# A change to a kernel

A Trainium2 kernel in raw Bass. Each change is traced through the code before it is run; then its result is given, and at the end why.

## The inputs

From the reference program:

~~~python
kernel_name = 'mk_prb_d1_jaxref_r4_e9b5a7'
_drawn_inputs = setup_inputs
def setup_inputs(seed: int=0):
    np.random.seed(seed)
    _w = jnp.asarray
    def _L0_attn_setup():
        import jax, jax.numpy as jnp
        import numpy as np
        D_MODEL = 256
        N_HEAD = 16
        SEQ = 512
        BATCH = 2
        key = jax.random.key(seed)
        x = jax.random.normal(key, (BATCH, SEQ, D_MODEL), dtype=jnp.float32)
        return {'x': x}
    _L0_attn_in = _L0_attn_setup()
    def _L0_ffn_setup():
        import jax, jax.numpy as jnp
        import numpy as np
        LORA_DIM = 16
        LORA_TOKEN_INDEX = 1
        B, S, D, H = (4, 512, 256, 1024)
        key = jax.random.key(seed)
        ks = jax.random.split(key, 6)
        x = jax.random.normal(ks[0], (B, S, D), dtype=jnp.float32)
        W1 = jax.random.normal(ks[1], (H, D), dtype=jnp.float32) * 0.02
        b1 = jnp.zeros((H,), dtype=jnp.float32)
        W2 = jax.random.normal(ks[2], (D, H), dtype=jnp.float32) * 0.02
        b2 = jnp.zeros((D,), dtype=jnp.float32)
        scale = jnp.asarray(0.001, dtype=jnp.float32)
        return {'x': x, 'W1': W1, 'b1': b1, 'W2': W2, 'b2': b2, 'scale': scale}
    _L0_ffn_in = _L0_ffn_setup()
    _d = {'L0_attn_x': _L0_attn_in['x'], 'L0_ffn_W1': _L0_ffn_in['W1'], 'L0_ffn_b1': _L0_ffn_in['b1'], 'L0_ffn_W2': _L0_ffn_in['W2'], 'L0_ffn_b2': _L0_ffn_in['b2'], 'L0_ffn_scale': _L0_ffn_in['scale']}
    _x0 = _d['L0_attn_x']
    _d['L0_attn_x'] = jax.random.normal(jax.random.fold_in(jax.random.key(seed), 1), (8, 1024, 256), dtype=_x0.dtype)
    del _x0
    return _d
def setup_inputs(seed=0):
    import zlib
    import numpy as np
    out = dict(_drawn_inputs(seed))
    spreads = {'L0_ffn_b1': (0.0, 0.313), 'L0_ffn_b2': (0.0, 0.1)}
    factors = {}
    for name, (base, spread) in spreads.items():
        noise = np.random.default_rng([zlib.crc32(name.encode()), seed]).standard_normal(out[name].shape)
        drawn = base * np.exp(spread * noise) if base else spread * noise
        out[name] = jnp.asarray(drawn.astype(out[name].dtype))
    for name, factor in factors.items():
        out[name] = (out[name] * factor).astype(out[name].dtype)
    return out
~~~

## The kernel

This version passes the check below.

~~~python
from contextlib import ExitStack
import concourse.bass as bass
from concourse import mybir
FP32 = mybir.dt.float32
FP32R = mybir.dt.float32r
FP16 = mybir.dt.float16
I32 = mybir.dt.int32
ALU = mybir.AluOpType
ACT = mybir.ActivationFunctionType
B, S, D, HID = 8, 1024, 256, 1024
P = 128
HEADS, HD = 16, 16
NT = S // P
DT = D // P
MT = HID // P
BANK = 512
GH = 4
GROUPS = HEADS // GH
VW = 32
QSCALE = 1024.0
EXP_SCALE = HD ** -0.5 / QSCALE ** 2
EPS = 1e-5
CHUNK = 512
TB = CHUNK // P
NLORA = 4
HEAD_ROWS = 4 * HD
SLOTS = [
    [(0, 0, 512)],
    [(1, 128, 384), (3, 384, 128)],
    [(0, 512, 512)],
    [(2, 256, 256), (6, 768, 256)],
    [(1, 512, 512)],
    [(4, 512, 512)],
    [(2, 512, 512)],
    [(5, 640, 384), (7, 896, 128)],
    [(3, 512, 512)],
]
NS = len(SLOTS)
HALF_DONE = (3, NS - 1)
SEQ = NS * GROUPS
ALL = B * SEQ
RING = 3
assert all(sum(n for _, _, n in segs) == BANK for segs in SLOTS)
assert sum(n for segs in SLOTS for _, _, n in segs) == sum(S - P * kb for kb in range(NT))
def columns(i):
    at = 0
    for kb, q0, n in SLOTS[i]:
        yield kb, q0, n, at, q0 == kb * P
        at += n
DIAG = [sum(c[4] for c in columns(i)) for i in range(NS)]
def masks_before(slot):
    return slot // NS * sum(DIAG) + sum(DIAG[:slot % NS])
PAIRS = SEQ // 2
BETWEEN = {
    2: [("ffn2", 0, 0, 0, 12, 0)],
    11: [("ffn2", 1, 0, 0, 12, 0)],
}
BEHIND = {
    0: [("ffn2", 1, 3, 12, 24, 1)],
    1: [("ffn1", 0)],
    2: [("ffn2", 0, 0, 12, 24, 0)],
    3: [("ffn2", 0, 1, 0, 12, 0)],
    4: [("ffn2", 0, 1, 12, 24, 0)],
    5: [("ffn2", 0, 2, 0, 8, 0), ("xn", 0)],
    6: [("ffn2", 0, 2, 8, 16, 0), ("xn", 1)],
    7: [("ffn2", 0, 2, 16, 24, 0), ("xn", 2)],
    8: [("ffn2", 0, 3, 0, 12, 0)],
    9: [("ffn2", 0, 3, 12, 24, 0)],
    10: [("xn", 3), ("ffn1", 1)],
    11: [("ffn2", 1, 0, 12, 24, 0)],
    12: [("ffn2", 1, 1, 0, 12, 0)],
    13: [("ffn2", 1, 1, 12, 24, 0)],
    14: [("ffn2", 1, 2, 0, 8, 0)],
    15: [("ffn2", 1, 2, 8, 16, 0)],
    16: [("ffn2", 1, 2, 16, 24, 0)],
    17: [("ffn2", 1, 3, 0, 12, 0)],
}
FFN2_PASSES = 3 * MT
LN_STATS, LN_RSTD, LN_APPLY, ADD_B2 = 2, 3, (3, 4), (7, 9)
SCALE_ODD, ADD_M1, SPLIT_XT, SPLIT_M1, ADD_M2, COPY_V, SPLIT_M2 = 10, 10, 11, 12, 15, 16, 0
ADD_O = ((17, 0), (2, 1))
PIECES = 4
XT_USES = 4
EARLY = 2
def work_of(table, b, p):
    for what, *arg in table.get(p, ()):
        before = arg.pop() if what == "ffn2" else 0
        if what == "ffn2" and 0 <= b - before or what != "ffn2" and b < B and (what != "xn" or b + 1 < B):
            if b - before < B:
                yield what, b - before + (what == "xn"), *arg
def _uses():
    pieces = [("xn", 0, u) for u in range(XT_USES)]
    for b in range(B + 1):
        for p in range(PAIRS if b < B else 1):
            for what, *key in (*work_of(BETWEEN, b, p), *work_of(BEHIND, b, p)):
                pieces += [(what, *key, m) for m in range(MT)] if what == "ffn1" else [(what, *key)]
    bank, had, end = {}, [0, 0], {}
    for what, *key in pieces:
        piece = (what, *key[:3])
        if piece not in bank:
            first_use = what == "xn" and key[0] == 0
            at = key[2] % 2 if what == "ffn1" else key[1] % 2 if first_use else int(what == "xn")
            bank[piece] = at, had[at]
            had[at] += 1
        if what != "ffn2" or key[4] == FFN2_PASSES:
            end[piece] = len(end)
    return {piece: (*bank[piece], end[piece]) for piece in bank}
USE = _uses()
assert len(USE) == XT_USES * B + B * (2 * MT + 2 * TB)
STACK_DMAS = 1 + GH // 2
STORE_DMAS = 3
def attention_ffn(nc, x, w1t, w2t, b1, b2, scale, out):
    ctx = ExitStack()
    with ctx:
        def sb(name, shape, dt=FP32):
            return ctx.enter_context(nc.sbuf_tensor(name, shape, dt))
        def pb(name, shape):
            return ctx.enter_context(nc.psum_tensor(name, shape, FP32))
        def sem(name):
            return ctx.enter_context(nc.semaphore(name))
        k_dram = nc.dram_tensor("k_dram", [B, HEADS, HD, 2, S], FP16, kind="Internal").ap()
        q_dram = nc.dram_tensor("q_dram", [B, HEADS, HD, 2, 2, S], FP16, kind="Internal").ap()
        o_dram = nc.dram_tensor("o_dram", [B, S, D], FP32, kind="Internal").ap()
        even_dram = nc.dram_tensor("even_dram", [B, 2 * NLORA, D], FP32, kind="Internal").ap()
        q_stack = sb("q_stack", [P, 2, 2, S], FP16)
        k_stack = sb("k_stack", [P, 2, 2, S], FP16)
        probs = sb("probs", [P, RING, GH, BANK])
        v_ones = sb("v_ones", [P, NT, HEADS, VW])
        xn = sb("xn", [P, NT, D])
        xt_w2 = sb("xt_w2", [P, DT * S])
        xt = xt_w2[:, :].rearrange("p (t s) -> p t s", t=DT)
        w2 = xt_w2[:, :].rearrange("p (t o) -> p t o", t=MT)
        w1 = sb("w1", [P, DT, HID])
        xt_hi = sb("xt_hi", [P, DT, S], FP32R)
        xt_lo = sb("xt_lo", [P, DT, S], FP32R)
        xt_pair = sb("xt_pair", [P, 2, DT, S], FP16)
        w1_hi = sb("w1_hi", [P, DT, HID], FP32R)
        w1_lo = sb("w1_lo", [P, DT, HID], FP32R)
        w2_hi = sb("w2_hi", [P, MT, D], FP32R)
        w2_lo = sb("w2_lo", [P, MT, D], FP32R)
        gelu = sb("gelu", [P, 2, CHUNK])
        g_hi = sb("g_hi", [P, MT, CHUNK], FP32R)
        g_lo = sb("g_lo", [P, MT, CHUNK], FP32R)
        even = sb("even", [P, 2 * NLORA, D])
        odd = sb("odd", [P, DT, 2 * NLORA])
        acc = sb("acc", [P, 2, NT, D])
        o_sb = sb("o_sb", [P, BANK])
        rden = sb("rden", [P, BANK // VW, 1])
        o_norm = sb("o_norm", [P, 2, BANK // VW, HD])
        o_tok = sb("o_tok", [P, TB, D])
        stats = sb("stats", [P, NT, 6])
        mean_var = sb("mean_var", [P, NT, 2])
        var_eps = sb("var_eps", [P, NT, 1])
        rstd = sb("rstd", [P, NT, 1])
        newton = sb("newton", [P, NT, 1])
        ident = sb("ident", [P, P])
        b1_sb = sb("b1_sb", [P, MT])
        b2_sb = sb("b2_sb", [P, D])
        scale_sb = sb("scale_sb", [P, 1])
        scores = pb("scores", [P, 2, 2 * BANK])
        o_ps = pb("o_ps", [P, 2, BANK])
        work = pb("work", [P, 2, BANK])
        consts_in, b1_in = sem("consts_in"), sem("b1_in")
        ident_zero, ident_made, v_ones_made = sem("ident_zero"), sem("ident_made"), sem("v_ones_made")
        x_in = [sem("x_in0"), sem("x_in1")]
        acc_in, w1_in, w2_in = sem("acc_in"), sem("w1_in"), sem("w2_in")
        stacks_in = [sem("stacks_in0"), sem("stacks_in1")]
        even_out, even_in, out_stored = sem("even_out"), sem("even_in"), sem("out_stored")
        group0_out, xn_half_ready = sem("group0_out"), sem("xn_half_ready")
        pair_out = [sem(f"pair_out{t}") for t in range(DT)]
        scores_ready, exp_done, masked, pv_done = sem("scores_ready"), sem("exp_done"), sem("masked"), sem("pv_done")
        o_evac = [sem("o_evac0"), sem("o_evac1")]
        o_normed, o_in = sem("o_normed"), sem("o_in")
        o_stored = [sem("o_stored0"), sem("o_stored1")]
        work_ready = sem("work_ready")
        work_free = [sem("work_free0"), sem("work_free1")]
        g_split, m2_added, gelu_early = sem("g_split"), sem("m2_added"), sem("gelu_early")
        w1_ready, w2_ready = sem("w1_ready"), sem("w2_ready")
        xn_ready, pair_ready, xt_split, v_ready = sem("xn_ready"), sem("pair_ready"), sem("xt_split"), sem("v_ready")
        acc_done, last_ready = sem("acc_done"), sem("last_ready")
        chain = sem("chain")
        block = ctx.enter_context(nc.Block())
        @block.sync
        def _(sp):
            def load_x(b):
                for half in range(2):
                    blocks = slice(NT // 2 * half, NT // 2 * (half + 1))
                    sp.dma_start(xn[:, blocks, :], x[b, :, :].rearrange("(t p) d -> p t d", p=P)[:, blocks, :])\
                      .then_inc(x_in[half], 16)
            def load_acc(b):
                sp.dma_start(acc[:, b % 2, :, :], x[b, :, :].rearrange("(t p) d -> p t d", p=P)).then_inc(acc_in, 16)
            def store_acc(b, half):
                blocks = slice(TB * half, TB * (half + 1))
                sp.wait_ge(acc_done, 2 * b + half + 1)
                sp.dma_start(out[b, :, :].rearrange("(t p) d -> p t d", p=P)[:, blocks, :], acc[:, b % 2, blocks, :])\
                  .then_inc(out_stored, 16)
            def load_w1():
                sp.dma_start(w1[:, :, :], w1t.rearrange("(t p) h -> p t h", p=P)).then_inc(w1_in, 16)
            def load_w2():
                sp.dma_start(w2, w2t.rearrange("(t p) o -> p t o", p=P)).then_inc(w2_in, 16)
            def store_even(b):
                sp.dma_start(even_dram[b, :, :], xn[1:1 + 4 * NLORA:2, 0, :]).then_inc(even_out, 16)
            def load_even(b):
                sp.wait_ge(even_out, 16 * b + 16)
                sp.dma_start(even[:, :, :], even_dram[b, :, :].partition_broadcast(P)).then_inc(even_in, 16)
            def store_heads(b, first, count, done):
                t, row = first * HD // P, first * HD % P
                heads, rows = slice(first, first + count), slice(row, row + count * HD)
                sp.dma_start(k_dram[b, heads, :, :, :].rearrange("h c a s -> (h c) a s"),
                             xt_pair[rows, :, t, :]).then_inc(done, 16)
                for part in range(2):
                    sp.dma_start(q_dram[b, heads, :, :, part, :].rearrange("h c a s -> (h c) a s"),
                                 xt_pair[rows, part, t, :].unsqueeze(1).broadcast_to([count * HD, 2, S]))\
                      .then_inc(done, 16)
            def load_stacks(b, g):
                sp.dma_start(q_stack[:, g % 2, :, :],
                             q_dram[b, GH * g:GH * (g + 1), :, :, :, :].rearrange("(u h) c a e s -> (h c a e) u s", h=2))\
                  .then_inc(stacks_in[g % 2], 16)
                for u in range(GH // 2):
                    first = GH * g + 2 * u
                    sp.dma_start(k_stack[:, g % 2, u, :],
                                 k_dram[b, first:first + 2, :, :, :].rearrange("h c a s -> (h c a) s").unsqueeze(1)
                                 .broadcast_to([HEAD_ROWS, 2, S])).then_inc(stacks_in[g % 2], 16)
            def store_o(b, g, half):
                sp.wait_ge(o_normed, 2 * (GROUPS * b + g) + half + 1)
                for j in range(GH):
                    col = HD * (GH * g + j)
                    sp.dma_start(o_dram[b, BANK * half:BANK * (half + 1), col:col + HD].rearrange("(a r) d -> r a d", r=VW),
                                 o_norm[VW * j:VW * (j + 1), half, :, :]).then_inc(o_stored[half], 16)
            def load_o(b, half):
                last = (b, half) == (B - 1, 1)
                cols = D - GH * HD if last else D
                sp.wait_ge(o_stored[half], 16 * GH * (GROUPS * (b + 1) - last))
                if b or half:
                    sp.wait_ge(acc_done, 2 * b + half)
                sp.dma_start(o_tok[:, :, 0:cols], o_dram[b, BANK * half:BANK * (half + 1), 0:cols]
                             .rearrange("(t p) d -> p t d", p=P)).then_inc(o_in, 16)
            def scored(slots):
                sp.wait_ge(scores_ready, 2 * slots)
            load_x(0)
            sp.dma_start(scale_sb[:, :], scale.partition_broadcast(P)).then_inc(consts_in, 16)
            sp.dma_start(b2_sb[:, :], b2.partition_broadcast(P)).then_inc(consts_in, 16)
            sp.dma_start(b1_sb[:, :], b1).then_inc(b1_in, 16)
            load_w1()
            sp.wait_ge(xn_ready, 1)
            store_even(0)
            sp.wait_ge(pair_ready, 1)
            store_heads(0, 0, GH, group0_out)
            sp.wait_ge(group0_out, 16 * STORE_DMAS)
            load_stacks(0, 0)
            load_even(0)
            sp.wait_ge(xt_split, 1)
            load_w2()
            load_acc(0)
            store_heads(0, GH, GH, pair_out[0])
            for t in range(1, DT):
                sp.wait_ge(pair_ready, t + 1)
                store_heads(0, HEADS // DT * t, HEADS // DT, pair_out[t])
            for t in range(DT):
                sp.wait_ge(pair_out[t], 16 * STORE_DMAS)
            load_stacks(0, 1)
            for b in range(B):
                more = b + 1 < B
                if more:
                    sp.wait_ge(v_ready, GROUPS * (b + 1))
                    load_x(b + 1)
                    sp.wait_ge(w1_ready, b + 1)
                    load_w1()
                if b:
                    store_o(b - 1, GROUPS - 1, 1)
                    load_o(b - 1, 1)
                store_o(b, 0, 0)
                if b:
                    store_acc(b - 1, 1)
                scored(SEQ * b + NS)
                load_stacks(b, 2)
                if more:
                    if b:
                        sp.wait_ge(out_stored, 32 * b)
                    load_acc(b + 1)
                    sp.wait_ge(xn_ready, b + 2)
                    store_even(b + 1)
                    sp.wait_ge(m2_added, b + 1)
                    load_even(b + 1)
                store_o(b, 0, 1)
                store_o(b, 1, 0)
                if more:
                    sp.wait_ge(pair_ready, DT * (b + 1) + 1)
                    store_heads(b + 1, 0, HEADS // DT, pair_out[0])
                scored(SEQ * b + 2 * NS)
                load_stacks(b, 3)
                store_o(b, 1, 1)
                if more:
                    sp.wait_ge(pair_ready, DT * (b + 1) + 2)
                    store_heads(b + 1, HEADS // DT, HEADS // DT, pair_out[1])
                store_o(b, 2, 0)
                if more:
                    sp.wait_ge(xt_split, b + 2)
                    load_w2()
                    for t in range(DT):
                        sp.wait_ge(pair_out[t], 16 * STORE_DMAS * (b + 2))
                    scored(SEQ * b + 3 * NS)
                    load_stacks(b + 1, 0)
                store_o(b, 2, 1)
                store_o(b, 3, 0)
                load_o(b, 0)
                if more:
                    scored(SEQ * (b + 1))
                    load_stacks(b + 1, 1)
                store_acc(b, 0)
            load_o(B - 1, 1)
            store_acc(B - 1, 1)
            sp.wait_ge(out_stored, 32 * B)
        @block.gpsimd
        def _(pool):
            pool.memset(ident[:, :], 0.0).then_inc(ident_zero, 1)
            pool.memset(v_ones[:, :, :, HD:HD + 1], 1.0)
            pool.memset(v_ones[:, :, :, HD + 1:VW], 0.0).then_inc(v_ones_made, 1)
            pool.wait_ge(ident_zero, 1)
            pool.affine_select(out=ident[:, :], in_=ident[:, :], compare_op=ALU.not_equal, fill=1.0, base=0,
                               pattern=[[-1, P]], channel_multiplier=1).then_inc(ident_made, 1)
            for slot in range(ALL):
                if not DIAG[slot % NS]:
                    continue
                pool.wait_ge(exp_done, 2 * slot + 2)
                for _, _, _, at, diagonal in columns(slot % NS):
                    if diagonal:
                        blk = probs[:, slot % RING, :, at:at + P]
                        pool.affine_select(out=blk, in_=blk, compare_op=ALU.is_ge, fill=0.0, base=0,
                                           pattern=[[0, GH], [1, P]], channel_multiplier=-1).then_inc(masked, 1)
        @block.scalar
        def _(act):
            def exps(slot):
                for half in range(2):
                    act.wait_ge(scores_ready, 2 * slot + half + 1)
                    act.activation(probs[:, slot % RING, 2 * half:2 * half + 2, :].rearrange("p h q -> p (h q)"),
                                   scores[:, half, :], ACT.Exp, scale=EXP_SCALE).then_inc(exp_done, 1)
            def gelus(b, c):
                for m in range(MT):
                    bank, had, end = USE["ffn1", b, c, m]
                    done = MT * (2 * b + c) + m
                    if m < EARLY:
                        act.wait_ge(work_free[bank], had + 1)
                        act.activation(gelu[:, m % 2, :], gelu[:, m % 2, :], ACT.Gelu,
                                       bias=b1_sb[:, m:m + 1]).then_inc(gelu_early, 1)
                        continue
                    act.wait_ge(work_ready, end + 1)
                    act.wait_ge(g_split, done - 1)
                    act.activation(gelu[:, m % 2, :], work[:, bank, :], ACT.Gelu,
                                   bias=b1_sb[:, m:m + 1]).then_inc(work_free[bank], 1)
            exps(0)
            exps(1)
            act.wait_ge(b1_in, 16)
            for b in range(B):
                for p in range(PAIRS):
                    slot = SEQ * b + 2 * p
                    for ahead in (slot + 2, slot + 3):
                        if ahead < ALL:
                            exps(ahead)
                    for what, of, *arg in work_of(BEHIND, b, p):
                        if what == "ffn1":
                            gelus(of, *arg)
        @block.tensor
        def _(pe):
            def bank_for(*piece):
                bank, had, _ = USE[piece]
                if had:
                    pe.wait_ge(work_free[bank], had)
                return bank
            def scores_of(slot):
                b, g, i = slot // SEQ, slot // NS % GROUPS, slot % NS
                if i == 0:
                    pe.wait_ge(stacks_in[g % 2], 16 * STACK_DMAS * (2 * b + g // 2 + 1))
                for half in range(2):
                    if 2 * slot + half >= 2:
                        pe.wait_ge(exp_done, 2 * slot + half - 1)
                    for kb, q0, n, at, _ in columns(i):
                        for h in range(2):
                            rows = slice(HEAD_ROWS * h, HEAD_ROWS * (h + 1))
                            last = pe.matmul(scores[:, half, h * BANK + at:h * BANK + at + n],
                                             k_stack[rows, g % 2, half, kb * P:(kb + 1) * P],
                                             q_stack[rows, g % 2, half, q0:q0 + n], start=at == 0, stop=True,
                                             skip_group_check=True)
                    last.then_inc(scores_ready, 1)
            def times_v(slot):
                b, g, i = slot // SEQ, slot // NS % GROUPS, slot % NS
                if i == 0:
                    pe.wait_ge(v_ready, GROUPS * b + g + 1)
                pe.wait_ge(exp_done, 2 * slot + 2)
                masks = masks_before(slot)
                for kb, q0, n, at, diagonal in columns(i):
                    half = q0 // BANK
                    if diagonal:
                        masks += 1
                        pe.wait_ge(masked, masks)
                    if kb == 0 and slot >= NS:
                        pe.wait_ge(o_evac[half], GROUPS * b + g)
                    for j in range(GH):
                        last = pe.matmul(o_ps[VW * j:VW * (j + 1), half, q0 % BANK:q0 % BANK + n],
                                         v_ones[:, kb, GH * g + j, :], probs[:, slot % RING, j, at:at + n],
                                         start=kb == 0, stop=True, skip_group_check=True)
                last.then_inc(pv_done, 1)
            def ffn1(b, c):
                tok = slice(CHUNK * c, CHUNK * (c + 1))
                if c == 0:
                    pe.wait_ge(w1_ready, b + 1)
                    pe.wait_ge(xt_split, b + 1)
                for m in range(MT):
                    hid = slice(P * m, P * (m + 1))
                    bank = bank_for("ffn1", b, c, m)
                    passes = [(w, xx, t) for t in range(DT) for w, xx in ((w1_hi, xt_hi), (w1_hi, xt_lo), (w1_lo, xt_hi))]
                    for n, (w, xx, t) in enumerate(passes):
                        last = pe.matmul(work[:, bank, :], w[:, t, hid], xx[:, t, tok],
                                         start=n == 0, stop=n == len(passes) - 1)
                    last.then_inc(work_ready, 1)
            def ffn2(b, c, tb, first, until):
                if first == 0 and tb == 0:
                    pe.wait_ge(w2_ready, b + 1)
                    pe.wait_ge(g_split, MT * (2 * b + c + 1))
                bank = bank_for("ffn2", b, c, tb) if first == 0 else USE["ffn2", b, c, tb][0]
                tok = slice(P * tb, P * (tb + 1))
                passes = [(gg, w, m) for m in range(MT) for gg, w in ((g_hi, w2_hi), (g_hi, w2_lo), (g_lo, w2_hi))]
                for n in range(first, until):
                    gg, w, m = passes[n]
                    last = pe.matmul(work[:, bank, 0:D], gg[:, m, tok], w[:, m, :],
                                     start=n == 0, stop=n == FFN2_PASSES - 1)
                if until == FFN2_PASSES:
                    last.then_inc(work_ready, 1)
            def transpose_xn(b, u):
                if b == 0 and u == 0:
                    pe.wait_ge(xn_half_ready, 1)
                else:
                    pe.wait_ge(xn_ready, b + 1)
                bank = bank_for("xn", b, u)
                for t in range(BANK // P):
                    last = pe.transpose(work[:, bank, P * t:P * (t + 1)],
                                        xn[:, 4 * (u % 2) + t, P * (u // 2):P * (u // 2 + 1)], ident[:, :])
                last.then_inc(work_ready, 1)
            pe.wait_ge(ident_made, 1)
            for u in range(XT_USES):
                transpose_xn(0, u)
            scores_of(0)
            scores_of(1)
            for b in range(B + 1):
                for p in range(PAIRS if b < B else 1):
                    slot = SEQ * b + 2 * p
                    if slot + 2 < ALL:
                        scores_of(slot + 2)
                    if slot < ALL:
                        times_v(slot)
                        times_v(slot + 1)
                    for what, of, *arg in work_of(BETWEEN, b, p):
                        ffn2(of, *arg)
                    if slot + 3 < ALL:
                        scores_of(slot + 3)
                    for what, of, *arg in work_of(BEHIND, b, p):
                        if what == "ffn1":
                            ffn1(of, *arg)
                        elif what == "ffn2":
                            ffn2(of, *arg)
                        else:
                            transpose_xn(of, *arg)
            pe.wait_ge(o_evac[1], GROUPS * B)
            for t in range(TB):
                last = pe.transpose(scores[:, 0, P * t:P * (t + 1)], o_sb[:, P * t:P * (t + 1)], ident[:, :])
            last.then_inc(last_ready, 1)
        @block.vector
        def _(dve):
            links = [0]
            def link(ins):
                links[0] += 1
                ins.then_inc(chain, 1)
                dve.wait_ge(chain, links[0])
            def ln_stats(b):
                for t in range(NT):
                    if t % (NT // 2) == 0:
                        dve.wait_ge(x_in[t // (NT // 2)], 16 * b + 16)
                    ins = dve.bn_stats(stats[:, t, :], xn[:, t, :])
                link(ins)
                for t in range(NT):
                    ins = dve.bn_aggr(mean_var[:, t, :], stats[:, t, :])
                link(ins)
            def ln_rstd():
                link(dve.tensor_scalar(var_eps[:, :, :], mean_var[:, :, 1:2], EPS, None, ALU.add))
                link(dve.tensor_scalar(newton[:, :, :].bitcast(I32), var_eps[:, :, :].bitcast(I32), 1, None,
                                       ALU.logical_shift_right))
                link(dve.tensor_scalar(rstd[:, :, :].bitcast(I32), newton[:, :, :].bitcast(I32), -1.0,
                                       float(0x5F3759DF), ALU.mult, ALU.add))
                for _ in range(3):
                    link(dve.scalar_tensor_tensor(newton[:, :, :], rstd[:, :, :], -0.5, rstd[:, :, :], ALU.mult, ALU.mult))
                    link(dve.tensor_tensor(newton[:, :, :], newton[:, :, :], var_eps[:, :, :], ALU.mult))
                    link(dve.scalar_tensor_tensor(rstd[:, :, :], newton[:, :, :], 1.5, rstd[:, :, :], ALU.add, ALU.mult))
            def ln_apply(half, done):
                for t in range(NT // 2 * half, NT // 2 * (half + 1)):
                    ins = dve.tensor_scalar(xn[:, t, :], xn[:, t, :], mean_var[:, t, 0:1], rstd[:, t, :],
                                            ALU.subtract, ALU.mult)
                if done is not None:
                    ins.then_inc(done, 1)
            def evac_xt(b, u):
                bank, _, end = USE["xn", b, u]
                dve.wait_ge(work_ready, end + 1)
                dve.tensor_copy(xt[:, u // 2, BANK * (u % 2):BANK * (u % 2 + 1)], work[:, bank, :])\
                   .then_inc(work_free[bank], 1)
            def evacuated(*piece):
                bank, had, _ = USE[piece]
                dve.wait_ge(work_free[bank], had + 1)
            def split_pair(b, t):
                evacuated("xn", b, 2 * t)
                evacuated("xn", b, 2 * t + 1)
                dve.wait_ge(pair_out[t], 16 * STORE_DMAS * b)
                link(dve.tensor_scalar(xt_pair[:, 0, t, :], xt[:, t, :], QSCALE, None, ALU.mult))
                dve.scalar_tensor_tensor(xt_pair[:, 1, t, :], xt[:, t, :], QSCALE, xt_pair[:, 0, t, :],
                                         ALU.mult, ALU.subtract).then_inc(pair_ready, 1)
            def split(hi, lo, full, done):
                link(dve.tensor_copy(hi, full))
                dve.tensor_tensor(lo, full, hi.bitcast(FP32), ALU.subtract).then_inc(done, 1)
            def scale_odd():
                rows = xt[:, :, 2:2 + 4 * NLORA:2]
                link(dve.tensor_scalar(odd[:, :, :], rows, scale_sb[:, 0:1], None, ALU.mult))
            def split_pieces(hi, lo, full, done):
                n = hi.shape[1] // PIECES
                pieces = [slice(n * i, n * (i + 1)) for i in range(PIECES)]
                for cols in pieces:
                    ins = dve.tensor_copy(hi[:, cols], full[:, cols])
                link(ins)
                for cols in pieces:
                    ins = dve.tensor_tensor(lo[:, cols], full[:, cols], hi[:, cols].bitcast(FP32), ALU.subtract)
                ins.then_inc(done, 1)
            def split_xt():
                split_pieces(xt_hi[:, :, :].rearrange("p t s -> p (t s)"), xt_lo[:, :, :].rearrange("p t s -> p (t s)"),
                             xt_w2[:, :], xt_split)
            def copy_v(g):
                dve.tensor_copy(v_ones[:, :, GH * g:GH * (g + 1), 0:HD],
                                xn[:, :, GH * HD * g:GH * HD * (g + 1)].rearrange("p t (h d) -> p t h d", h=GH))\
                   .then_inc(v_ready, 1)
            def add_m1(b):
                dve.wait_ge(w1_in, 16 * b + 16)
                dve.wait_ge(even_in, 16 * b + 16)
                for t in range(DT):
                    for i in range(NLORA):
                        part = w1[:, t, D * i:D * (i + 1)]
                        ins = dve.scalar_tensor_tensor(part, even[:, i, :], odd[:, t, i:i + 1], part, ALU.mult, ALU.add)
                link(ins)
            def split_m1():
                split_pieces(w1_hi[:, :, :].rearrange("p t h -> p (t h)"), w1_lo[:, :, :].rearrange("p t h -> p (t h)"),
                             w1[:, :, :].rearrange("p t h -> p (t h)"), w1_ready)
            def add_m2(b):
                dve.wait_ge(w2_in, 16 * b + 16)
                step = HID // D
                cols = D // NLORA
                w2_v = w2.rearrange("p (c t) o -> p c t o", t=DT)
                for t in range(DT):
                    for i in range(NLORA):
                        part = w2_v[:, :, t, cols * i:cols * (i + 1)]
                        ins = dve.scalar_tensor_tensor(
                            part, even[:, NLORA + i, :].rearrange("p (a c) -> p c a", c=step),
                            odd[:, t, NLORA + i:NLORA + i + 1], part, ALU.mult, ALU.add)
                ins.then_inc(m2_added, 1)
                dve.wait_ge(m2_added, b + 1)
            def split_m2():
                split_pieces(w2_hi[:, :, :].rearrange("p t o -> p (t o)"), w2_lo[:, :, :].rearrange("p t o -> p (t o)"),
                             xt_w2[:, :], w2_ready)
            def add_b2(b, half):
                dve.wait_ge(acc_in, 16 * b + 16)
                part = acc[:, b % 2, TB * half:TB * (half + 1), :]
                link(dve.tensor_tensor(part, part, b2_sb[:, :].unsqueeze(1).broadcast_to([P, TB, D]), ALU.add))
            def evac_o(slot):
                half = HALF_DONE.index(slot % NS)
                dve.wait_ge(pv_done, slot + 1)
                ins = dve.transpose(o_sb[:, :], o_ps[:, half, :])
                ins.then_inc(o_evac[half], 1)
                dve.wait_ge(o_evac[half], slot // NS + 1)
                o_t = o_sb[:, :].rearrange("p (a c) -> p a c", c=VW)
                link(dve.reciprocal(rden[:, :, :], o_t[:, :, HD:HD + 1]))
                dve.wait_ge(o_stored[half], 16 * GH * (slot // NS))
                dve.tensor_tensor(o_norm[:, half, :, :], o_t[:, :, 0:HD],
                                  rden[:, :, :].broadcast_to([P, BANK // VW, HD]), ALU.mult).then_inc(o_normed, 1)
                dve.wait_ge(o_normed, 2 * (slot // NS) + half + 1)
            def add_o(b, half):
                dve.wait_ge(o_in, 16 * (2 * b + half + 1))
                if (b, half) == (B - 1, 1):
                    part = acc[:, b % 2, TB:NT, 0:D - GH * HD]
                    dve.tensor_tensor(part, part, o_tok[:, :, 0:D - GH * HD], ALU.add)
                else:
                    part = acc[:, b % 2, TB * half:TB * (half + 1), :]
                    dve.tensor_tensor(part, part, o_tok[:, :, :], ALU.add).then_inc(acc_done, 1)
            def last_o():
                dve.wait_ge(pv_done, ALL)
                dve.tensor_copy(o_sb[:, :], o_ps[:, 1, :]).then_inc(o_evac[1], 1)
                dve.wait_ge(last_ready, 1)
                o_t = scores[:, 0, 0:BANK].rearrange("p (t h c) -> p t h c", t=TB, h=GH)
                sums = rden[:, :, :].rearrange("p (t h) c -> p t h c", t=TB)
                link(dve.reciprocal(sums, o_t[:, :, :, HD:HD + 1]))
                norm = o_norm[:, 1, :, :].rearrange("p (t h) c -> p t h c", t=TB)
                dve.wait_ge(o_stored[1], 16 * GH * (GROUPS * B - 1))
                link(dve.tensor_tensor(norm, o_t[:, :, :, 0:HD], sums.broadcast_to([P, TB, GH, HD]), ALU.mult))
                part = acc[:, (B - 1) % 2, TB:NT, D - GH * HD:D].rearrange("p t (h c) -> p t h c", h=GH)
                dve.tensor_tensor(part, part, norm, ALU.add).then_inc(acc_done, 1)
            def add_ffn(b, c, tb):
                bank, _, end = USE["ffn2", b, c, tb]
                dve.wait_ge(work_ready, end + 1)
                part = acc[:, b % 2, TB * c + tb, :]
                dve.tensor_tensor(part, part, work[:, bank, 0:D], ALU.add).then_inc(work_free[bank], 1)
                evacuated("ffn2", b, c, tb)
            def split_gelu(b, c):
                for m in range(EARLY):
                    bank, _, end = USE["ffn1", b, c, m]
                    dve.wait_ge(work_ready, end + 1)
                    dve.tensor_copy(gelu[:, m % 2, :], work[:, bank, :]).then_inc(work_free[bank], 1)
                for m in range(MT):
                    if m < EARLY:
                        dve.wait_ge(gelu_early, EARLY * (2 * b + c) + m + 1)
                    else:
                        evacuated("ffn1", b, c, m)
                    split(g_hi[:, m, :], g_lo[:, m, :], gelu[:, m % 2, :], g_split)
            dve.wait_ge(v_ones_made, 1)
            ln_stats(0)
            ln_rstd()
            ln_apply(0, xn_half_ready)
            ln_apply(1, xn_ready)
            for t in range(DT):
                for half in range(2):
                    dve.wait_ge(work_ready, 2 * t + half + 1)
                    tok = slice(BANK * half, BANK * (half + 1))
                    link(dve.tensor_scalar(xt_pair[:, 0, t, tok], work[:, half, :], QSCALE, None, ALU.mult))
                    ins = dve.scalar_tensor_tensor(xt_pair[:, 1, t, tok], work[:, half, :], QSCALE,
                                                   xt_pair[:, 0, t, tok], ALU.mult, ALU.subtract)
                ins.then_inc(pair_ready, 1)
                for half in range(2):
                    evac_xt(0, 2 * t + half)
            dve.wait_ge(xn_ready, 1)
            for g in range(GROUPS):
                copy_v(g)
            dve.wait_ge(consts_in, 32)
            for u in range(XT_USES):
                evacuated("xn", 0, u)
            scale_odd()
            split_xt()
            add_m1(0)
            split_m1()
            add_m2(0)
            split_m2()
            for b in range(B + 1):
                more = b + 1 < B
                for p in range(PAIRS if b < B else 1):
                    slot = SEQ * b + 2 * p
                    for s in (slot, slot + 1):
                        if s < ALL - 1 and s % NS in HALF_DONE:
                            evac_o(s)
                    if b == 0 and p == 2:
                        add_b2(0, 0)
                        add_b2(0, 1)
                    for what, of, *arg in work_of(BEHIND, b, p):
                        if what == "ffn1":
                            split_gelu(of, *arg)
                        elif what == "ffn2" and arg[3] == FFN2_PASSES:
                            add_ffn(of, *arg[:2])
                        elif what == "xn":
                            evac_xt(of, *arg)
                            if arg[0] == 1:
                                split_pair(of, 0)
                    if more and ("xn", XT_USES - 1) in BEHIND[p]:
                        split_pair(b + 1, 1)
                    for half in range(2):
                        at, later = ADD_O[half]
                        if p == at and 0 <= b - later < B:
                            add_o(b - later, half)
                    if p == SPLIT_M2 and 0 < b < B:
                        split_m2()
                    if more:
                        if p == LN_STATS:
                            ln_stats(b + 1)
                        if p == LN_RSTD:
                            ln_rstd()
                        if p == LN_APPLY[0]:
                            ln_apply(0, None)
                        if p == LN_APPLY[1]:
                            ln_apply(1, xn_ready)
                        if p in ADD_B2:
                            add_b2(b + 1, ADD_B2.index(p))
                        if p == SCALE_ODD:
                            scale_odd()
                        if p == SPLIT_XT:
                            split_xt()
                        if p == COPY_V:
                            for g in range(GROUPS - 1):
                                copy_v(g)
                        if p == ADD_M1:
                            add_m1(b + 1)
                        if p == SPLIT_M1:
                            split_m1()
                        if p == PAIRS - 1:
                            copy_v(GROUPS - 1)
                        if p == ADD_M2:
                            add_m2(b + 1)
            add_o(B - 1, 1)
            last_o()
def kernel(**inputs):
    import numpy as np
    import concourse.bacc as bacc
    from concourse.bass_utils import run_bass_kernel_spmd
    nc = bacc.Bacc("TRN2", target_bir_lowering=False, num_devices=1)
    arrays = {
        "x": np.ascontiguousarray(inputs["L0_attn_x"]),
        "w1t": np.ascontiguousarray(np.transpose(inputs["L0_ffn_W1"])),
        "w2t": np.ascontiguousarray(np.transpose(inputs["L0_ffn_W2"])),
        "b1": np.ascontiguousarray(np.transpose(np.reshape(inputs["L0_ffn_b1"], (MT, P)))),
        "b2": np.reshape(inputs["L0_ffn_b2"], (D,)),
        "scale": np.reshape(inputs["L0_ffn_scale"], (1,)),
    }
    args = [nc.dram_tensor(n, a.shape, mybir.dt.from_np(a.dtype), kind="ExternalInput").ap() for n, a in arrays.items()]
    args.append(nc.dram_tensor("out", (B, S, D), FP32, kind="ExternalOutput").ap())
    attention_ffn(nc, *args)
    r = run_bass_kernel_spmd(nc, [arrays], core_ids=[0])
    return r.results[0]["out"]
~~~

## The check

Each version is built for the chip and then run in the instruction-level simulator with its race detector on. The run must end, and the outputs must be finite and agree with the reference within bounds. A version can fail by a data race, a semaphore race, a deadlock, NaN or inf, wrong values, a read of memory that it has not written, or a refusal by the build. The simulator fills memory that was never written with NaN and refuses most reads of bytes that still belong to an earlier tile. The race detector takes semaphore waits and drains, with what follows from them, as order. Queue order serves between TensorE's matmuls and transposes, except in the row-tile case below; on another engine it does not order a compute instruction's write after an earlier compute instruction's read, whatever the distance. It also counts as data races, when nothing orders them, two engines on one PSUM bank and 32-partition quadrant, reads included; two matmuls from different row tiles of one tiling mode into one bank and quadrant; and two Pool instructions in which different Q7 cores both read or both write the same 16 partitions, the cores being counted from each operand's start partition. A wait on an engine's compute instruction covers its earlier compute instructions. Most reads of SBUF or PSUM bytes last written under another tensor's name are refused, padding included.

## Change 1, to the kernel above

~~~diff
--- before.py
+++ after.py
@@ -79,6 +79,9 @@
 LN_STATS, LN_RSTD, LN_APPLY, ADD_B2 = 2, 3, (3, 4), (7, 9)
 SCALE_ODD, ADD_M1, SPLIT_XT, SPLIT_M1, ADD_M2, COPY_V, SPLIT_M2 = 10, 10, 11, 12, 15, 16, 0
 ADD_O = ((17, 0), (2, 1))
+LAST = (B - 1, 1)
+LAST_ADD_O = (17, 15)
+ORDER_O = {(b, half): 2 * b + (half if b < B - 1 else 1 - half) + 1 for b in range(B) for half in range(2)}
 PIECES = 4
 XT_USES = 4
 EARLY = 2
@@ -177,7 +180,7 @@
         g_split, m2_added, gelu_early = sem("g_split"), sem("m2_added"), sem("gelu_early")
         w1_ready, w2_ready = sem("w1_ready"), sem("w2_ready")
         xn_ready, pair_ready, xt_split, v_ready = sem("xn_ready"), sem("pair_ready"), sem("xt_split"), sem("v_ready")
-        acc_done, last_ready = sem("acc_done"), sem("last_ready")
+        o_added, last_ready, last_done = sem("o_added"), sem("last_ready"), sem("last_done")
         chain = sem("chain")
         block = ctx.enter_context(nc.Block())
         @block.sync
@@ -191,7 +194,10 @@
                 sp.dma_start(acc[:, b % 2, :, :], x[b, :, :].rearrange("(t p) d -> p t d", p=P)).then_inc(acc_in, 16)
             def store_acc(b, half):
                 blocks = slice(TB * half, TB * (half + 1))
-                sp.wait_ge(acc_done, 2 * b + half + 1)
+                if (b, half) == LAST:
+                    sp.wait_ge(last_done, 1)
+                else:
+                    sp.wait_ge(o_added, ORDER_O[b, half])
                 sp.dma_start(out[b, :, :].rearrange("(t p) d -> p t d", p=P)[:, blocks, :], acc[:, b % 2, blocks, :])\
                   .then_inc(out_stored, 16)
             def load_w1():
@@ -228,11 +234,11 @@
                     sp.dma_start(o_dram[b, BANK * half:BANK * (half + 1), col:col + HD].rearrange("(a r) d -> r a d", r=VW),
                                  o_norm[VW * j:VW * (j + 1), half, :, :]).then_inc(o_stored[half], 16)
             def load_o(b, half):
-                last = (b, half) == (B - 1, 1)
+                last = (b, half) == LAST
                 cols = D - GH * HD if last else D
                 sp.wait_ge(o_stored[half], 16 * GH * (GROUPS * (b + 1) - last))
-                if b or half:
-                    sp.wait_ge(acc_done, 2 * b + half)
+                if ORDER_O[b, half] > 1:
+                    sp.wait_ge(o_added, ORDER_O[b, half] - 1)
                 sp.dma_start(o_tok[:, :, 0:cols], o_dram[b, BANK * half:BANK * (half + 1), 0:cols]
                              .rearrange("(t p) d -> p t d", p=P)).then_inc(o_in, 16)
             def scored(slots):
@@ -302,13 +308,14 @@
                     scored(SEQ * b + 3 * NS)
                     load_stacks(b + 1, 0)
                 store_o(b, 2, 1)
+                if b == B - 1:
+                    load_o(b, 1)
                 store_o(b, 3, 0)
                 load_o(b, 0)
                 if more:
                     scored(SEQ * (b + 1))
                     load_stacks(b + 1, 1)
                 store_acc(b, 0)
-            load_o(B - 1, 1)
             store_acc(B - 1, 1)
             sp.wait_ge(out_stored, 32 * B)
         @block.gpsimd
@@ -453,6 +460,11 @@
                         ffn2(of, *arg)
                     if slot + 3 < ALL:
                         scores_of(slot + 3)
+                    if b == B:
+                        pe.wait_ge(o_evac[1], GROUPS * B)
+                        for t in range(TB):
+                            last = pe.transpose(scores[:, 0, P * t:P * (t + 1)], o_sb[:, P * t:P * (t + 1)], ident[:, :])
+                        last.then_inc(last_ready, 1)
                     for what, of, *arg in work_of(BEHIND, b, p):
                         if what == "ffn1":
                             ffn1(of, *arg)
@@ -460,10 +472,6 @@
                             ffn2(of, *arg)
                         else:
                             transpose_xn(of, *arg)
-            pe.wait_ge(o_evac[1], GROUPS * B)
-            for t in range(TB):
-                last = pe.transpose(scores[:, 0, P * t:P * (t + 1)], o_sb[:, P * t:P * (t + 1)], ident[:, :])
-            last.then_inc(last_ready, 1)
         @block.vector
         def _(dve):
             links = [0]
@@ -577,16 +585,14 @@
                                   rden[:, :, :].broadcast_to([P, BANK // VW, HD]), ALU.mult).then_inc(o_normed, 1)
                 dve.wait_ge(o_normed, 2 * (slot // NS) + half + 1)
             def add_o(b, half):
-                dve.wait_ge(o_in, 16 * (2 * b + half + 1))
-                if (b, half) == (B - 1, 1):
-                    part = acc[:, b % 2, TB:NT, 0:D - GH * HD]
-                    dve.tensor_tensor(part, part, o_tok[:, :, 0:D - GH * HD], ALU.add)
-                else:
-                    part = acc[:, b % 2, TB * half:TB * (half + 1), :]
-                    dve.tensor_tensor(part, part, o_tok[:, :, :], ALU.add).then_inc(acc_done, 1)
-            def last_o():
+                cols = D - GH * HD if (b, half) == LAST else D
+                dve.wait_ge(o_in, 16 * ORDER_O[b, half])
+                part = acc[:, b % 2, TB * half:TB * (half + 1), 0:cols]
+                dve.tensor_tensor(part, part, o_tok[:, :, 0:cols], ALU.add).then_inc(o_added, 1)
+            def evac_last():
                 dve.wait_ge(pv_done, ALL)
                 dve.tensor_copy(o_sb[:, :], o_ps[:, 1, :]).then_inc(o_evac[1], 1)
+            def add_last():
                 dve.wait_ge(last_ready, 1)
                 o_t = scores[:, 0, 0:BANK].rearrange("p (t h c) -> p t h c", t=TB, h=GH)
                 sums = rden[:, :, :].rearrange("p (t h) c -> p t h c", t=TB)
@@ -595,7 +601,7 @@
                 dve.wait_ge(o_stored[1], 16 * GH * (GROUPS * B - 1))
                 link(dve.tensor_tensor(norm, o_t[:, :, :, 0:HD], sums.broadcast_to([P, TB, GH, HD]), ALU.mult))
                 part = acc[:, (B - 1) % 2, TB:NT, D - GH * HD:D].rearrange("p t (h c) -> p t h c", h=GH)
-                dve.tensor_tensor(part, part, norm, ALU.add).then_inc(acc_done, 1)
+                link(dve.tensor_tensor(part, part, norm, ALU.add))
             def add_ffn(b, c, tb):
                 bank, _, end = USE["ffn2", b, c, tb]
                 dve.wait_ge(work_ready, end + 1)
@@ -645,8 +651,12 @@
                 for p in range(PAIRS if b < B else 1):
                     slot = SEQ * b + 2 * p
                     for s in (slot, slot + 1):
-                        if s < ALL - 1 and s % NS in HALF_DONE:
+                        if s == ALL - 1:
+                            evac_last()
+                        elif s < ALL and s % NS in HALF_DONE:
                             evac_o(s)
+                    if b == B:
+                        add_last()
                     if b == 0 and p == 2:
                         add_b2(0, 0)
                         add_b2(0, 1)
@@ -662,7 +672,7 @@
                     if more and ("xn", XT_USES - 1) in BEHIND[p]:
                         split_pair(b + 1, 1)
                     for half in range(2):
-                        at, later = ADD_O[half]
+                        at, later = ADD_O[half] if b < B - 1 or b == B - 1 and p < LAST_ADD_O[1] else (LAST_ADD_O[half], 0)
                         if p == at and 0 <= b - later < B:
                             add_o(b - later, half)
                     if p == SPLIT_M2 and 0 < b < B:
@@ -693,8 +703,7 @@
                             copy_v(GROUPS - 1)
                         if p == ADD_M2:
                             add_m2(b + 1)
-            add_o(B - 1, 1)
-            last_o()
+            dve.sem_inc(last_done, 1)
 def kernel(**inputs):
     import numpy as np
     import concourse.bacc as bacc
~~~

### Trace

1. The diff, hunk by hunk.
 - Constants: `LAST`=(7,1), `LAST_ADD_O`=(17,15), `ORDER_O` ranks the output halves.
 - Semaphores: `acc_done` goes; `o_added` and `last_done` come.
 - `store_acc`: half (7,1) waits on `last_done`, the others on `o_added`.
 - `load_o`: the guard on `o_tok` reuse now uses `ORDER_O - 1`.
 - SP: `load_o(7,1)` moves between `store_o(7,2,1)` and `store_o(7,3,0)`.
 - PE: the four transposes of `o_sb` into `scores[:,0,0:512]` move ahead of the last `ffn2` part at b=8.
 - DVE: `add_o` always increments `o_added`; `last_o` splits into `evac_last` and `add_last`.
 - DVE loop: `evac_last` at slot 287, `add_last` at b=8, `add_o(7,1)` at b=7, p=15, and a closing `dve.sem_inc(last_done, 1)`.

2. The order of additions against `ORDER_O`. For b<7, p=2 gives `add_o(b-1,1)` and p=17 gives `add_o(b,0)`. At b=7, p<15 keeps `ADD_O[1]`=(2,1), so p=2 gives `add_o(6,1)`. From p=15 the pairs are (17,0) and (15,0), so p=15 gives `add_o(7,1)` and p=17 gives `add_o(7,0)`. At b=8, p=0, neither 17 nor 15 matches. The sequence is (0,0)=1, (0,1)=2, …, (6,0)=13, (6,1)=14, (7,1)=15, (7,0)=16. `2 * b + (half if b < B - 1 else 1 - half) + 1` yields exactly these.

3. SP's load order: is `o_in` counted in the same order? SP issues `load_o(6,1)`, then in b=7 `load_o(7,1)`, then `load_o(7,0)`, ranks 14, 15 and 16. Each load waits `o_added` for rank-1, so `o_tok` is free and only one load is in flight on `o_in`. Waits of 240 and 256 are therefore unambiguous.

4. Can the moved `load_o(7,1)` hang? It waits `o_stored[1]` ≥ 16·4·31 = 1984, the 31 half-1 stores up to `store_o(7,2,1)`, which stands just ahead of it. That store waits `o_normed` ≥ 62, reached by `evac_o` at batch slot 26, p=13. `add_o(7,1)` at p=15 comes later on DVE. `load_o(7,0)` then waits `o_added` ≥ 15, supplied at p=15, and `store_o(7,3,0)` needs slot 30, which DVE evacuates at p=15 before `add_o`. No cycle appears.

5. Coverage of DRAM columns: `load_o(7,1)` reads columns 0:192, heads of groups 0 to 2, all stored under the 1984 wait. This closes.

6. `evac_last` at p=17: slot 286 is 7 within its group and is skipped; slot 287 is `ALL - 1`. It waits `pv_done` ≥ 288. The last reader of `o_sb`, the multiply of `evac_o` at slot 30, was followed by a wait on `o_normed`. `o_evac[1]` becomes 32, and PE waits `GROUPS * B`=32, which only this copy can complete. SP's and PE's other needs do not sit behind it.

7. PE transposes into `scores` half 0: the last exponentials were awaited by `times_v(287)` through `exp_done` ≥ 576. The half-finished `ffn2(7,1,3)` lies in `work`, another bank, so its accumulation bits survive. DVE reads `scores` after `last_ready`; PE meanwhile writes only `work`. No bank conflict.

8. `add_last`: `rden` and `o_norm[:,1]` are free by earlier waits and `o_stored[1]` ≥ 1984. Each instruction is linked. It takes one PSUM input at most. The following `add_ffn(7,1,3)` is ordered behind it by the chain wait.

9. `last_done`: the plain increment runs on the sequencer, and the Trainium skill warns (PSUM page) that such an increment does not prove completion of earlier engine work. Here the instruction before it on DVE is `evacuated("ffn2", b, c, tb)` of `add_ffn(7,1,3)`, a wait on that addition's own increment, which covers earlier DVE work. This closes.

10. The moved `add_o(7,1)` against its new neighbours. It now sits at b=7, p=15, while half 1's FFN additions are unfinished: `add_ffn(7,1,2)` comes at p=16 (`16: [("ffn2", 1, 2, 16, 24, 0)]`) and `add_ffn(7,1,3)` at b=8. Before the change every `add_ffn` of a half preceded its `add_o`, except for the last tile, where `last_o`'s columns and the closing waits came after.
 `add_o` writes and reads `acc[:, 1, 4:8, 0:192]`, ending with `.then_inc(o_added, 1)` and no DVE wait. `add_ffn(7,1,2)` reads and writes `acc[:, 1, 6, 0:256]`. They overlap on block 6, columns 0:192. Does any wait order them?

11. What DVE executes between them. At p=15 after `add_o`: `SPLIT_M2` needs p=0; `more` is false for b=7, so no linked LayerNorm, split or copy runs. At p=16: batch slots 32 and 33 are 5 and 6 within their group, not in `HALF_DONE` (3, 8), so no `evac_o`. Then comes only `dve.wait_ge(work_ready, end + 1)` and the `tensor_tensor`.

12. Could `work_ready` carry the order indirectly? It is incremented by PE's matmul pass 23 at p=16. PE between p=15 and p=16 waits on `exp_done` and `masked`; its `o_evac` waits in group 3 belong to slots 27 and 29 and concern older evacuations. The bank for this piece was taken at p=14. ACT's exponentials wait on `scores_ready`, and Pool waits on `exp_done`. The only waiter on `o_added` = 15 is SP in `load_o(7,0)`, whose result `o_in` reaches DVE only at p=17. Nothing connects `add_o(7,1)` to the wait of p=16.

13. So `add_ffn(7,1,2)` writes block 6 after an unordered read by `add_o` and reads bytes that `add_o` has just written. The check does not accept DVE queue order for a write after an earlier read, at any distance. The Trainium skill (VectorE, on DRAIN) also says the drain does not make a same-engine read-after-write safe. The other direction closes: `add_ffn(7,1,1)` at p=13 ended with its own `evacuated` wait.

14. Weighing. Counts, order of loads, the PE move and the final store all close. The unlinked `add_o(7,1)` ahead of `add_ffn(7,1,2)` on `acc[:, 1, 6, 0:192]` holds on every schedule, since no wait between them covers `add_o(7,1)`. A data race on SBUF between two VectorE instructions is the forecast.

Verdict before the run: it fails with a data race (chance of passing: 6 in 100).

### Result

The version failed with a data race.

~~~text
RaceCondition: Single-core race (core 0)
READ(acc) without proper synchronization with prior op WRITE(acc) which is DVE instruction #1286, but this READ is only synchronized with DVE instructions through #1285.
Prior Instruction I-12121 : DVE TensorTensor wait:S[o_in]>=240 out=[dt.float32@acc_set+3072:[[4096, 128], [256, 4], [1, 192]]] in=[dt.float32@acc_set+3072:[[4096, 128], [256, 4], [1, 192]], dt.float32@o_tok_set:[[1024, 128], [256, 4], [1, 192]]] op=AluOpType.add  update:S[o_added]++1
Current Instruction I-12123 : DVE TensorTensor wait:S[work_ready]>=223 out=[dt.float32@acc_set+3584:[[4096, 128], [1, 256]]] in=[dt.float32@acc_set+3584:[[4096, 128], [1, 256]], dt.float32@work_set:[[1024, 128], [1, 256]]] op=AluOpType.add  update:S[work_free0]++1
~~~

## Trying a fix

Steps 10 to 13 found this fault: I-12121 is `add_o(7,1)`, waiting `o_in` for 240, and I-12123 is `add_ffn(7,1,2)`. Element offset 3584 is block 6, inside the four blocks from 3072. DVE instruction #1286 needs a wait on its `o_added` increment.

~~~diff
--- before.py
+++ after.py
@@ -590,4 +590,5 @@
                 part = acc[:, b % 2, TB * half:TB * (half + 1), 0:cols]
                 dve.tensor_tensor(part, part, o_tok[:, :, 0:cols], ALU.add).then_inc(o_added, 1)
+                dve.wait_ge(o_added, ORDER_O[b, half])
             def evac_last():
                 dve.wait_ge(pv_done, ALL)
~~~

`ORDER_O` follows the sequence of additions, so DVE waits for exactly the increment it has just queued, 15 for half (7,1). Both later tiles, blocks 6 and 7, then follow the addition. No other engine is needed for the wait, so no cycle arises. What remains is the closing `last_done` increment and the moved transposes, hidden until now; their waits recount cleanly. Chance of passing: 90 in 100.

The patched version passed the check.

For the check, the run confirms the missing wait, and with it the load order, moved transposes and `last_done`; the patched version was not run on a chip. The patch is a real completion wait and keeps the whole change. It orders more than needed: all 16 calls of `add_o` now wait, though by the code only half (7,1) needs it. No other place needs mending.

## Why change 1 failed

The deciding rule is the check's: queue order on VectorE does not order a later access behind an earlier write. Before the change, `add_o(B - 1, 1)` stood after the loop, behind the `evacuated` wait of every `add_ffn` of its half.

On a chip the harm is unclear. The Trainium skill's VectorE page calls such a read unsafe, but its measured tensor case is stale tail columns; here block 7 is written after block 6.

The trace in hindsight. Steps 10 to 13 decided it.

Step 10 has one false clause: "except for the last tile, where `last_o`'s columns and the closing waits came after". There was no exception. `add_ffn(7,1,3)` ran at b=8, p=0, and `add_o(B - 1, 1)` and `last_o()` both followed the loop, so all four tiles of that half preceded its `add_o`.

The last sentence of step 6 is also false for SP: `store_acc(7,0)` waits for `o_added` = 16, and `add_o(7,0)` at p=17 stands behind `evac_last` on VectorE, as does `last_done`. It is harmless, since `evac_last` waits only on `pv_done`, which needs neither store.

The patched version showed no second fault, and the trace named none.

To carry over. When an in-place add is moved earlier among other adds to the same buffer on VectorE, find the next VectorE access that overlaps its bytes, and check that a drain, or a wait on the completion of the moved add or of a later VectorE instruction, direct or through other engines, comes before it.
